# A change to a kernel

A Trainium2 kernel in raw Bass. Each change is traced through the code before it is run; then its result is given, and at the end why.

## The inputs

From the reference program:

~~~python
kernel_name = 'mk_gnn_ffn_d1_gnn_r8_e6b54f'
_drawn_inputs = setup_inputs
def setup_inputs(seed: int=0):
    np.random.seed(seed)
    _w = jnp.asarray
    def _rec_inputs():
        import jax
        import jax.numpy as jnp
        _gk = jax.random.key(seed)
        x = -0.0006008 + 1.001 * jax.random.normal(jax.random.fold_in(_gk, 1), (6250, 256), jnp.float32)
        src = jax.random.randint(jax.random.fold_in(_gk, 2), (100000,), 0, 6250, jnp.int32)
        dst = jax.random.randint(jax.random.fold_in(_gk, 3), (100000,), 0, 6250, jnp.int32)
        _o = jnp.argsort(dst, stable=True)
        src = src[_o]
        dst = dst[_o]
        return (x, src, dst)
    x, src, dst = _rec_inputs()
    def _L0_gnn_setup():
        import jax, jax.numpy as jnp
        import numpy as np
        N_NODES = 1250
        N_EDGES = 40000
        D_IN = 256
        D_OUT = 256
        key = jax.random.key(seed)
        k1, k2, k3, k4 = jax.random.split(key, 4)
        x = jax.random.normal(k1, (N_NODES, D_IN), dtype=jnp.float32)
        edge_index = jax.random.randint(k2, (2, N_EDGES), 0, N_NODES, dtype=jnp.int64)
        weight = jax.random.normal(k3, (2 * D_IN, D_OUT), dtype=jnp.float32) / np.sqrt(2 * D_IN)
        bias = jax.random.normal(k4, (D_OUT,), dtype=jnp.float32)
        return {'x': x, 'edge_index': edge_index, 'weight': weight, 'bias': bias}
    _L0_gnn_all = _L0_gnn_setup()
    _L0_gnn_in = {k: v for k, v in _L0_gnn_all.items() if k in ('weight', 'bias')}
    del _L0_gnn_all
    def _L0_ffn_setup():
        import math
        import jax, jax.numpy as jnp
        import numpy as np
        CAPACITY_FACTOR = 1.25
        key = jax.random.key(seed)
        ks = jax.random.split(key, 5)
        B, L, D, F, E = (8, 1024, 256, 1024, 8)
        h = jax.random.normal(ks[0], (B, L, D), dtype=jnp.float32)
        gate_w = jax.random.normal(ks[1], (D, E), dtype=jnp.float32) * 0.02
        gate_b = jnp.zeros((E,), dtype=jnp.float32)
        w1 = jax.random.normal(ks[2], (E, D, F), dtype=jnp.float32) * (1.0 / math.sqrt(D))
        b1 = jnp.zeros((E, F), dtype=jnp.float32)
        w2 = jax.random.normal(ks[3], (E, F, D), dtype=jnp.float32) * (1.0 / math.sqrt(F))
        b2 = jnp.zeros((E, D), dtype=jnp.float32)
        return {'h': h, 'gate_w': gate_w, 'gate_b': gate_b, 'w1': w1, 'b1': b1, 'w2': w2, 'b2': b2}
    _L0_ffn_all = _L0_ffn_setup()
    _L0_ffn_in = {k: v for k, v in _L0_ffn_all.items() if k in ('gate_w', 'gate_b', 'w1', 'b1', 'w2', 'b2')}
    del _L0_ffn_all
    return {'x': x, 'src': src, 'dst': dst, 'L0_gnn_weight': _L0_gnn_in['weight'], 'L0_gnn_bias': _L0_gnn_in['bias'], 'L0_ffn_gate_w': _L0_ffn_in['gate_w'], 'L0_ffn_gate_b': _L0_ffn_in['gate_b'], 'L0_ffn_w1': _L0_ffn_in['w1'], 'L0_ffn_b1': _L0_ffn_in['b1'], 'L0_ffn_w2': _L0_ffn_in['w2'], 'L0_ffn_b2': _L0_ffn_in['b2']}
def setup_inputs(seed=0):
    import zlib
    import numpy as np
    out = dict(_drawn_inputs(seed))
    spreads = {'L0_ffn_gate_b': (0.0, 0.1), 'L0_ffn_b1': (0.0, 0.8), 'L0_ffn_b2': (0.0, 0.8)}
    factors = {}
    for name, (base, spread) in spreads.items():
        noise = np.random.default_rng([zlib.crc32(name.encode()), seed]).standard_normal(out[name].shape)
        drawn = base * np.exp(spread * noise) if base else spread * noise
        out[name] = jnp.asarray(drawn.astype(out[name].dtype))
    for name, factor in factors.items():
        out[name] = (out[name] * factor).astype(out[name].dtype)
    return out
~~~

## The kernel

This version passes the check below. Parts that the changes do not touch are left out, as marked.

~~~python
import numpy as np
import concourse.bass as bass
from concourse import mybir
from contextlib import ExitStack
FP32 = mybir.dt.float32
BF16 = mybir.dt.bfloat16
I32 = mybir.dt.int32
I16 = mybir.dt.int16
ALU = mybir.AluOpType
ACT = mybir.ActivationFunctionType
AX = mybir.AxisListType.X
P = 128
N = 6250
D = 256
E_EDGES = 100000
NB = -(-N // P)
LAST = N - (NB - 1) * P
TQ = 4
QE = TQ * P
QH = 98
NQ = 2 * QH
QS = 4
FULLQ = E_EDGES // QE
TAIL = E_EDGES - FULLQ * QE
PAD_DST = 16383
XG = 7
XA = 6
LASTA = LAST // 16 * 16
ROWSA = (FULLQ - QH) // 16 * 16
NG = NB // XG
EX = 8
F = 1024
JF = F // P
KD = D // P
CAP = -(-5 * N // (4 * EX))
CH = -(-CAP // P)
SLOTS = CH * P
ROW = 260
C_OFF, C_RSTD, C_GATE, C_NODE = D, D + 1, D + 2, D + 3
EPS = 1e-5
AW = D + 1
TRIPS = NQ // QS
C0 = EX
TABW = 2 * TRIPS + 6
NSLOTS = 2 * TRIPS + EX * CH + 6
RV = EX + 1
DISP_ROWS = EX * SLOTS + P
FAR = 1 << 20
def gnn_moe_layer(nc, x, src, dst, gnn_w, gnn_b, gate_w, gate_b, w1, b1, w2, b2, out):
    ds = bass.ds
    xn_d = nc.dram_tensor("xn_d", (N, D), FP32, kind="Internal").ap()
    disp_d = nc.dram_tensor("disp_d", (DISP_ROWS, ROW), FP32, kind="Internal").ap()
    ctx = ExitStack()
    with ctx:
        def sb(name, shape, dt):
            return ctx.enter_context(nc.sbuf_tensor(name, shape, dt))
        def pb(name, shape):
            return ctx.enter_context(nc.psum_tensor(name, shape, FP32))
        def sem(name):
            return ctx.enter_context(nc.semaphore(name))
        w1_sb = sb("w1_sb", [P, KD, EX * F], FP32)
        w2_sb = sb("w2_sb", [P, JF, EX * D], FP32)
        acc = sb("acc", [P, NB * AW], FP32)
# ... lines 64 to 85 left out
        qtab = sb("qtab", [1, NQ + QS, 2], I16)
# ... lines 87 to 96 left out
        row = sb("row", [P, ROW], FP32)
        slot = sb("slot", [P, 1], I32)
        sm = sb("sm", [P, 32], FP32)
# ... lines 100 to 114 left out
        def carve(flat, at, n):
            return flat[:, at:at + n]
        XW = XG * D
# ... lines 118 to 170 left out
        sel_ready = sem("sel_ready")
        visit_done = sem("visit_done")
        acc_done = sem("acc_done")
# ... lines 174 to 178 left out
        cat_ready = sem("cat_ready")
# ... lines 180 to 185 left out
        stat2_ready = sem("stat2_ready")
        deg_ready = sem("deg_ready")
        ln2_ready = sem("ln2_ready")
# ... lines 189 to 217 left out
        def chunks(t):
            return t - (C0 - 1)
        @block.sync
        def _(sp):
            def load_x(g):
                blocks = XG if g < NG - 1 else XG - 1
                pieces = ((0, 4), (4, XG)) if g == 0 else ((0, blocks),)
                for lo, hi in pieces:
                    sp.dma_start(xin[g][:, lo * D:hi * D].rearrange("p (b d) -> p b d", d=D),
                                 x[ds((g * XG + lo) * P, (hi - lo) * P), :].rearrange("(b p) d -> p b d", p=P)
                                 ).then_inc(xin_rest if lo else xin_in[g], 16)
                if g == NG - 1:
                    for lo, hi in ((0, LASTA), (LASTA, LAST)):
                        sp.dma_start(xin[g][lo:hi, (XG - 1) * D:XG * D], x[(NB - 1) * P + lo:(NB - 1) * P + hi, :]
                                     ).then_inc(xin_in[g], 16)
            def store_xn(g):
                blocks = XG if g < NG - 1 else XG - 1
                sp.dma_start(xn_d[ds(g * (XG * P), blocks * P), :].rearrange("(b p) d -> p b d", p=P),
                             xin[g][:, 0:blocks * D].rearrange("p (b d) -> p b d", d=D)).then_inc(xn_out, 16)
                if g == NG - 1:
                    for lo, hi in ((0, LASTA), (LASTA, LAST)):
                        sp.dma_start(xn_d[(NB - 1) * P + lo:(NB - 1) * P + hi, :],
                                     xin[g][lo:hi, (XG - 1) * D:XG * D]).then_inc(xn_out, 16)
            load_x(0)
            sp.wait_ge(stage_clear, 2)
# ... lines 243 to 249 left out
            def fill_block(i):
                sp.dma_start(disp_d[0:EX * SLOTS, :].rearrange("(e i p) c -> i p e c", p=P, i=CH)[ds(i, 1), :, :, :]
                             .rearrange("i p e c -> p (i e) c"),
                             hid[:, 0:ROW].rearrange("p (a c) -> p a c", a=1).to_broadcast((P, EX, ROW))
                             ).then_inc(fill_out, 16)
# ... lines 255 to 264 left out
            def load_weights(e, half):
                if half == 0:
                    for k in range(KD):
                        sp.dma_start(w1_sb[:, k, ds(e * F, F)],
                                     w1[ds(e, 1), k * P:(k + 1) * P, :].rearrange("e p f -> p (e f)")
                                     ).then_inc(weights_in, 16)
                else:
                    for j in range(0, JF, 4):
                        sp.dma_start(w2_sb[:, j:j + 4, ds(e * D, D)],
                                     w2[ds(e, 1), j * P:(j + 4) * P, :].rearrange("e (j p) f -> p (e j) f", p=P)
                                     ).then_inc(weights_in, 16)
# ... lines 276 to 278 left out
            def next_block(t, known):
                if known is None:
                    sp.load([blk2], ntab[0:1, ds(t, 1)])
                    return sp.snap(sp.snap(blk2, min_val=0, max_val=NB - 2) * P)
                return known * P
            def load_node(t, known=None, rows=P):
                b = next_block(t, known)
                if not (isinstance(t, int) and t == 0):
                    sp.wait_ge(xb_free, t)
                sp.dma_start(xb[0:rows, :], x[ds(b, rows), :]).then_inc(xb_in, 16)
            def load_xs(t):
                sp.sem_inc(sp_turn, 1)
                sp.load(code, ctab[0:1, ds(t, 1), :])
                sp.dma_start(xs[:, :], disp_d[ds(sp.snap(code[0], min_val=0, max_val=EX * SLOTS), P), :]
                             ).then_inc(xs_in, 16)
            def load_ys(t):
                sp.load(code, ctab[0:1, ds(t, 1), :])
                first = sp.snap(code[0], min_val=0, max_val=EX * SLOTS)
                e = sp.snap(code[1], min_val=0, max_val=EX - 1)
                if not isinstance(t, int):
                    sp.wait_ge(res_out, 16 * chunks(t))
                sp.dma_start(ys[:, :], disp_d[ds(first, P), :]).then_inc(ys_in, 16)
                sp.dma_start(b2_b[:, :], b2[ds(e, 1), :].to_broadcast((P, D))).then_inc(ys_in, 16)
            def trip(t, node=True, chunk=True, known=None, rows=P, next_known=None, next_rows=P, next_node=True,
                     weights=False, prev=True):
                if weights:
                    load_weights(t, 0)
                    load_weights(t, 1)
                if node:
                    if known is None:
                        sp.load([blk], ntab[0:1, ds(t, 1)])
                    b = sp.snap(sp.snap(blk, min_val=0, max_val=NB - 2) * P) if known is None else known * P
                    sp.wait_ge(x1_ready, t + 1)
                    sp.dma_start(out[ds(b, rows), :], row[0:rows, 0:D]).then_inc(x1_out, 16)
                    if next_node:
                        load_node(t + 1, next_known, next_rows)
                if chunk:
                    sp.wait_ge(code_ready, chunks(t))
                    sp.wait_ge(xc_ready, chunks(t))
                    if prev:
                        sp.sem_inc(sp_turn, 1)
                        sp.wait_ge(disp_out, 16 * t)
                        sp.wait_ge(x1_out, 16 * t)
                    load_xs(t + 1)
                    load_ys(t)
# ... lines 324 to 361 left out
        def _(pool):
# ... lines 363 to 374 left out
            pool.memset(half3[:, :], 1.5)
            pool.memset(ring[:, :, D:AW], 1.0).then_inc(pool_step, 1)
            pool.wait_ge(pool_step, 1)
            pool.affine_select(out=ident[:, :], in_=ident[:, :], compare_op=ALU.not_equal, fill=1.0,
# ... lines 379 to 412 left out
            def gather(t, k, j):
                if j == 0 and k % 2 == 0:
                    pool.wait_ge(idx_ready, t * 2 + (k // 2 + 1))
                pool.wait_ge(ring_free, (t * QS + k) * TQ + j + 1)
                pool.sem_inc(pool_turn, 1)
                pool.indirect_dma_start(
                    ring[:, (k % 2) * TQ + j, 0:D], None, xn_d[:, :],
                    bass.IndirectOffsetOnAxis(ap=idx[:, k * TQ + j:k * TQ + j + 1], axis=0)
                ).then_inc(gathered[(k % 2) * TQ + j], 16)
            def dispatch(t, rows=P, fill=False):
                pool.wait_ge(x1_out, 16)
                if fill:
                    pool.sem_inc(pool_turn, 1)
                    pool.wait_ge(fill_out, 16 * (t + 1))
                    pool.sem_inc(pool_turn, 1)
                pool.wait_ge(row_ready, t + 1)
                pool.sem_inc(pool_turn, 1)
                pool.indirect_dma_start(
                    disp_d[:, :], bass.IndirectOffsetOnAxis(ap=slot[0:rows, 0:1], axis=0), sent[0:rows, :], None,
                    bounds_check=EX * SLOTS - 1, oob_is_err=False).then_inc(disp_out, 16)
            def results(t):
                pool.wait_ge(res_ready, chunks(t))
                pool.sem_inc(pool_turn, 1)
                pool.indirect_dma_start(
                    out[:, :], bass.IndirectOffsetOnAxis(ap=node_i[:, 0:1], axis=0), ys[:, 0:D], None,
                    bounds_check=N - 1, oob_is_err=False).then_inc(res_out, 16)
            def quad(t, k):
                for j in range(TQ):
                    gather(t, k, j)
            def scatters(t, prev=True, chunk=True, rows=P, fill=False):
                if prev:
                    dispatch(t, rows, fill)
                if chunk:
                    results(t)
# ... lines 447 to 476 left out
        def _(act):
            def rsqrt_start(to, of, tmp, plus=0.0):
                act.activation(tmp, of, ACT.Ln, bias=plus)
                act.drain()
                return act.activation(to, tmp, ACT.Exp, scale=-0.5)
            act.preload_act_table_set("natural_log_exp_and_others")
            act.wait_ge(consts, 1)
            def rstd_start(first, groups):
                lo, hi = first * XG, (first + groups) * XG
                act.wait_ge(var1_ready, first + groups)
                rsqrt_start(nt1[:, lo:hi], mv1[:, 2 * lo + 1:2 * hi:2], ln1[:, lo:hi], eps_t[:, :]
                            ).then_inc(ln1_ready, 1)
# ... lines 489 to 505 left out
            def gather_rows(t, half):
                act.activation(idx[:, half * 2 * TQ:(half + 1) * 2 * TQ].rearrange("p (q j) -> p q j", j=TQ),
                               src_t[:, ds(t * QS + half * 2, 2), :], ACT.Copy).then_inc(idx_ready, 1)
            gather_rows(0, 0)
            act.wait_ge(valid_ready, 1)
            blk = act.alloc_register("node_block")
            code = [act.alloc_register(n) for n in ("chunk_row", "chunk_expert")]
            last, end, t_reg = (act.alloc_register(n) for n in ("last_node_slot", "chunk_end", "slot"))
            def prepare_node(t, known=None):
                if known is None:
                    act.load([blk], ntab[0:1, ds(t, 1)])
                    known = act.snap(blk, min_val=0, max_val=NB - 2)
                act.wait_ge(xb_in, 16 * (t + 1))
                act.wait_ge(deg_ready, t + 1)
                act.activation(cat[:, 0:D], xb[:, :], ACT.Identity, scale=rstd1[:, ds(known, 1)],
                               bias=off1[:, ds(known, 1)])
                act.activation(cat[:, D:2 * D], acc[:, ds(known * AW, D)], ACT.Identity, scale=sm[:, 21:22]
                               ).then_inc(cat_ready, 1)
            def late_trip(t, node=True, prev=True, next_node=True, next_known=None):
                c = chunks(t)
                if prev:
# ... lines 527 to 549 left out
            def chunk_rows(c):
                act.wait_ge(xs_in, 16 * c)
                act.activation(hid[:, 0:D], xs[:, 0:D], ACT.Identity, scale=xs[:, C_RSTD:C_RSTD + 1],
                               bias=xs[:, C_OFF:C_OFF + 1]).then_inc(xc_ready, 1)
            def out_bias(c):
                act.wait_ge(ys_in, 32 * c)
                act.activation(b2_b[:, :], b2_b[:, :], ACT.Identity, scale=ys[:, C_GATE:C_GATE + 1]
                               ).then_inc(bias_ready, 1)
            def exponent(t):
                act.wait_ge(logit_ready, t + 1)
                act.activation(g8[:, 1, :], g8[:, 0, :], ACT.Exp, scale=-1.0, bias=sm[:, 16:17],
                               accum_out=sm[:, 17:18])
                if not isinstance(t, int):
                    act.wait_ge(disp_out, 16 * t)
                act.activation(sent[:, :], row[:, :], ACT.Copy).then_inc(exp_ready, 1)
            def row_norm(t):
                act.wait_ge(z_ready, t + 1)
# ... lines 567 to 578 left out
            def hidden(c, h):
                act.wait_ge(hid_ps, 2 * c - 1 + h)
                act.activation(hid[:, h * 512:(h + 1) * 512], ps_h[:, h * 512:(h + 1) * 512],
                               ACT.Copy).then_inc(hid_ready, 1)
            def relus(c, e):
                for h in range(2):
                    act.wait_ge(hidt_ps, 2 * c - 1 + h)
                    for j in range(h * 4, h * 4 + 4):
                        done = act.activation(hid_t[:, j, :], ps_t[:, j, :], ACT.Relu,
                                              bias=b1_t[:, ds(e * JF + j, 1)])
                    done.then_inc(hidt_ready, 1)
            def next_row(t):
                act.wait_ge(var2_ready, t + 1)
                rsqrt_start(sm[:, 12:13], sm[:, 9:10], sm[:, 11:12], eps_t[:, :]).then_inc(ln2_ready, 1)
                act.wait_ge(stat2_ready, t + 1)
                act.activation(xl[:, :], row[:, 0:D], ACT.Identity, scale=row[:, C_RSTD:C_RSTD + 1],
                               bias=row[:, C_OFF:C_OFF + 1]).then_inc(xl_ready, 1)
            def trip(t, chunk=True, next_known=None):
                c = chunks(t)
                act.wait_ge(xl_ps, t + 1)
                act.activation(cat_t[:, 0:KD, :], ps_a[:, 0:KD, :], ACT.Copy).then_inc(xlt_ready, 1)
                gather_rows(t, 1)
                if chunk:
                    chunk_rows(c)
                    act.load(code, ctab[0:1, ds(t, 1), :])
                    e = act.snap(code[1], min_val=0, max_val=EX - 1)
                act.wait_ge(cat_ps, t + 1)
                act.activation(cat_t[:, :, :], ps_a[:, :, :], ACT.Copy).then_inc(catt_ready, 1)
                if chunk:
                    act.wait_ge(xc_ps, c)
                    act.activation(xc_t, ps_t[:, 0:KD, :], ACT.Copy).then_inc(xct_ready, 1)
                    out_bias(c)
                exponent(t)
                row_norm(t)
                if chunk:
                    hidden(c, 0)
                act.wait_ge(count_ps, t + 1)
                gather_rows(t + 1, 0)
                if chunk:
                    hidden(c, 1)
                    relus(c, e)
                next_row(t)
                prepare_node(t + 1, next_known)
# ... lines 622 to 646 left out
        def _(pe):
# ... lines 648 to 679 left out
            def visit(t, k, s, final, between=()):
                ps = ps_q[s]
                for j in range(TQ):
                    pe.wait_ge(gathered[(k % 2) * TQ + j], 16 * (2 * t + k // 2 + 1))
                    mm = pe.matmul(ps[:, 0:AW], sel[:, s, j, :], ring[:, (k % 2) * TQ + j, 0:AW],
                                   start=(j == 0), stop=(j == TQ - 1), skip_group_check=True)
                    if final:
                        mm.then_inc(ring_free, 1)
                    if j == TQ - 1:
                        if final:
                            mm = pe.matmul(ps[:, AW + 1:AW + 2], ones[:, :], ones[:, 0:1], start=True, stop=True,
                                           skip_group_check=True)
                        mm.then_inc(visit_done, 1)
                    if j < len(between):
                        between[j]()
            def quad(t, k, between):
                pe.reg_mov(b, ends_of[0])
                with pe.While(lambda: pe.snap(b) < pe.snap(ends_of[1])):
                    pe.wait_ge(sel_ready, pe.snap(n) + 1)
                    pe.wait_ge(acc_done, pe.snap(n) + 2)
                    visit(t, k, (k + 1) % 2, False)
                    pe.reg_add(n, n, 1)
                    pe.reg_add(b, b, 1)
                pe.wait_ge(sel_ready, pe.snap(n) + 1)
                pe.wait_ge(acc_done, pe.snap(n) + 1)
                visit(t, k, k % 2, True, between)
                pe.reg_add(n, n, 1)
            def trip(t, quads=True, node=True, prev=True, chunk=True, rows=P):
                c = chunks(t)
                expert = []
                def load_expert():
                    pe.load(code, ctab[0:1, ds(t, 1), :])
                    expert.append(pe.snap(code[1], min_val=0, max_val=EX - 1))
                def load_quad(k):
                    pe.load(ends_of, qtab[0:1, ds(t * QS + k, 1), :])
                def cat_transposes():
                    pe.wait_ge(cat_ready, t + 1)
                    for k in range(2 * KD):
                        last_ = pe.transpose(ps_a[:, k, :], cat[:, k * P:(k + 1) * P], ident[:, :])
                    last_.then_inc(cat_ps, 1)
                def xc_transposes():
                    pe.wait_ge(xc_ready, c)
                    for k in range(KD):
                        last_ = pe.transpose(ps_t[:, k, :], hid[:, k * P:(k + 1) * P], ident[:, :])
                    last_.then_inc(xc_ps, 1)
                def linear(h):
                    if h == 0:
                        pe.wait_ge(catt_ready, t + 1)
                    for k in (2 * h, 2 * h + 1):
                        last_ = pe.matmul(ps_a[:, 0:KD, :], cat_t[:, k, :], gw_sb[:, k, :],
                                          start=(k == 0), stop=(k == 2 * KD - 1))
                    if h == 1:
                        last_.then_inc(z_ready, 1)
                def up(h):
                    if h == 0:
                        pe.wait_ge(xct_ready, c)
                    for k in range(KD):
                        last_ = pe.matmul(ps_h[:, h * 512:(h + 1) * 512], xc_t[:, k, :],
                                          w1_sb[:, k, ds(expert[0] * F + h * 512, 512)],
                                          start=(k == 0), stop=(k == KD - 1))
                    last_.then_inc(hid_ps, 1)
                def hid_transposes(h):
                    pe.wait_ge(hid_ready, 2 * c - 1 + h)
                    for j in range(h * 4, h * 4 + 4):
                        last_ = pe.transpose(ps_t[:, j, :], hid[:, j * P:(j + 1) * P], ident[:, :])
                    last_.then_inc(hidt_ps, 1)
                def down(js):
                    for j in js:
                        if j == 0:
                            pe.wait_ge(y_read, c)
                            if prev:
                                pe.wait_ge(count_read, t + 1)
                        if j % 4 == 0:
                            pe.wait_ge(hidt_ready, 2 * c - 1 + j // 4)
                        last_ = pe.matmul(ps_b[:, 0:D], hid_t[:, j, :], w2_sb[:, j, ds(expert[0] * D, D)],
                                          start=(j == 0), stop=(j == JF - 1))
                    if js[-1] == JF - 1:
                        last_.then_inc(y_ready, 1)
                def xl_transposes():
                    pe.wait_ge(xl_ready, t + 1)
                    for k in range(KD):
                        last_ = pe.transpose(ps_a[:, k, :], xl[:, k * P:(k + 1) * P], ident[:, :])
                    last_.then_inc(xl_ps, 1)
                def gate():
                    pe.wait_ge(xlt_ready, t + 1)
                    for k in range(KD):
                        last_ = pe.matmul(ps_b[:, D + 2 * EX:D + 3 * EX], cat_t[:, k, :], gatew_sb[:, k, :],
                                          start=(k == 0), stop=(k == KD - 1))
                    last_.then_inc(logit_ps, 1)
                def counts():
                    pe.wait_ge(hot_ready, t + 1)
                    if chunk:
                        pe.wait_ge(y_read, c)
                    pe.matmul(ps_b[:, D:D + EX], tri[0:rows, :], hot[0:rows, :], start=True, stop=True)
                    pe.matmul(ps_b[:, D + EX:D + 2 * EX], ones[0:rows, :], hot[0:rows, :],
                              start=True, stop=True).then_inc(count_ps, 1)
                def steps(*parts_):
                    def run():
                        for on, f, *args in parts_:
                            if on:
                                f(*args)
                    return run
# ... lines 782 to 809 left out
            with pe.Fori(C0, TRIPS) as t:
                trip(t)
            pe.load([last], ends[0:1, 0:1])
            pe.reg_mov(t_reg, TRIPS)
            with pe.While(lambda: pe.snap(t_reg) < pe.snap(last) + 1):
                trip(pe.snap(t_reg, min_val=0, max_val=TABW - 2), quads=False)
                pe.reg_add(t_reg, t_reg, 1)
            trip(pe.snap(t_reg, min_val=0, max_val=TABW - 1), quads=False, node=False, rows=LAST)
            pe.reg_add(t_reg, t_reg, 1)
            pe.wait_ge(ends_ready, 1)
            pe.load([end], ends[0:1, 1:2])
            with pe.While(lambda: pe.snap(t_reg) < pe.snap(end)):
                trip(pe.snap(t_reg, min_val=0, max_val=NSLOTS - 1), quads=False, node=False, prev=False)
                pe.reg_add(t_reg, t_reg, 1)
        @block.vector
        def _(dve):
            def half_newton(v, r, to):
                dve.scalar_tensor_tensor(out=to, in0=v, scalar=r, in1=r, op0=ALU.mult, op1=ALU.mult)
                dve.drain()
                return dve.tensor_scalar(to, to, -0.5, 1.5, ALU.mult, ALU.add)
            dve.sem_inc(acc_done, 1)
            def edge_lists():
                dve.memset(src_t[:, NQ:NQ + 3, :], 0)
                dve.memset(dst_t[:, NQ:NQ + 3, :], PAD_DST)
                dve.memset(ps_q[1][:, 0:AW], 0.0)
                dve.wait_ge(stage_f, 1)
                rows = dst_f[0:QH, :].rearrange("p (h e) -> p h e", h=2)
                dve.tensor_reduce(qmm[0:QH, 0:2], rows, AX, ALU.min)
                dve.tensor_reduce(qmm[0:QH, 2:4], rows, AX, ALU.max)
                dve.drain()
                dve.tensor_scalar(qmm[0:QH, :], qmm[0:QH, :], float(N - 1), None, ALU.min)
                dve.drain()
                dve.tensor_copy(qmi[0:QH, :], qmm[0:QH, :])
                dve.drain()
                dve.tensor_scalar(qmi[0:QH, :], qmi[0:QH, :], 7, None, ALU.logical_shift_right)
                dve.drain()
                dve.tensor_copy(qmf[0:QH, :], qmi[0:QH, :]).then_inc(qblocks, 1)
            def quad_table():
                dve.wait_ge(qrow, 1)
                dve.memset(qtab[0:1, NQ:NQ + QS, :], 0)
                dve.tensor_copy(qtab[0:1, 0:NQ, :].rearrange("o q m -> o m q"),
                                ps_b[0:1, 0:4 * QH].rearrange("o (m q) -> o m q", m=2)).then_inc(qtab_ready, 1)
            def slot_tables():
                count, ta, tb, tc = tabs
                dve.memset(ta[:, :], float(NB))
                dve.drain()
                dve.tensor_reduce(ta[:, 0:TRIPS], ps_b[0:1, 0:NQ].rearrange("o (u k) -> o u k", k=QS), AX, ALU.min)
                dve.drain()
                cur, other = ta, tb
                step = 1
                while step < TRIPS:
                    dve.tensor_tensor(other[:, 0:TABW - step], cur[:, 0:TABW - step], cur[:, step:TABW],
                                      ALU.min)
                    dve.tensor_copy(other[:, TABW - step:TABW], cur[:, TABW - step:TABW])
                    dve.drain()
                    cur, other = other, cur
                    step *= 2
                dve.memset(tc[:, 0:2], 0.0)
                dve.tensor_copy(tc[:, 2:TABW], cur[:, 1:TABW - 1])
                dve.drain()
                dve.tensor_tensor(ta[:, 0:TABW], tc[:, 0:TABW], count[:, 0:TABW], ALU.subtract)
                dve.drain()
                cur, other = ta, tb
                step = 1
                while step < TABW:
                    dve.tensor_tensor(other[:, step:TABW], cur[:, step:TABW], cur[:, 0:TABW - step], ALU.min)
                    dve.tensor_copy(other[:, 0:step], cur[:, 0:step])
                    dve.drain()
                    cur, other = other, cur
                    step *= 2
                dve.memset(other[:, 0:1], 0.0)
                dve.tensor_tensor(other[:, 1:TABW], cur[:, 0:TABW - 1], count[:, 0:TABW - 1], ALU.add)
                dve.drain()
                dve.tensor_copy(ntab[:, :], other[:, 0:TABW])
                dve.tensor_scalar(last_f[:, :], other[:, TRIPS + 1:TRIPS + 2], -1.0, float(TRIPS + NB), ALU.mult, ALU.add)
                dve.tensor_tensor(tc[:, 0:TABW - 1], other[:, 1:TABW], other[:, 0:TABW - 1], ALU.subtract)
                dve.memset(tc[:, TABW - 1:TABW], 0.0)
                dve.drain().then_inc(vrow, 1)
                dve.tensor_copy(ends[:, 0:1], last_f[:, :]).then_inc(qtab_ready, 1)
                dve.wait_ge(valid_ps, 1)
                dve.memset(valid[:, 0:1], 0.0)
                dve.tensor_copy(valid[:, 1:TABW], ps_b[:, 0:TABW - 1])
                dve.drain()
                dve.memset(ps_b[:, 0:D], 0.0)
                dve.memset(ps_a[:, :, :], 0.0)
                dve.drain().then_inc(valid_ready, 1)
# ... lines 896 to 909 left out
            def rstds(first, groups):
# ... lines 911 to 921 left out
                dve.scalar_tensor_tensor(out=off1[:, lo:hi], in0=mean, scalar=-1.0, in1=rstd1[:, lo:hi],
                                         op0=ALU.mult, op1=ALU.mult).then_inc(rstd_ready, 1)
            def normal(g):
                for b in range(XA, XG):
                    c = g * XG + b
                    xn = dve.tensor_scalar(xin[g][:, b * D:(b + 1) * D], xin[g][:, b * D:(b + 1) * D],
                                           mv1[:, 2 * c:2 * c + 1], rstd1[:, c:c + 1], ALU.subtract, ALU.mult)
                xn.then_inc(xn_dve, 1)
# ... lines 930 to 946 left out
            dve.wait_ge(edges_copied, 5)
            def select(q, s, b):
                dve.scalar_tensor_tensor(
                    out=sel[:, s, :, :], in0=lane[:, :].rearrange("p (j m) -> p j m", j=1).to_broadcast((P, TQ, P)),
                    scalar=block0[:, ds(b, 1)],
                    in1=dst_t[:, ds(q, 1), :].rearrange("p q j -> p (q j)").rearrange("p (j m) -> p j m", m=1)
                    .to_broadcast((P, TQ, P)),
                    op0=ALU.add, op1=ALU.is_equal).then_inc(sel_ready, 1)
            def add(s, b):
                to = acc[:, ds(b * AW, AW)]
                dve.tensor_tensor(to, to, ps_q[s][:, 0:AW], ALU.add).then_inc(acc_done, 1)
            n = dve.alloc_register("visits")
            b = dve.alloc_register("visit_block")
            pending = dve.alloc_register("pending_block")
            ends_of = [dve.alloc_register("first_block"), dve.alloc_register("last_block")]
            dve.reg_mov(n, 0)
            dve.reg_mov(pending, 0)
            slot_tables()
            dve.drain()
            blk = dve.alloc_register("node_block")
            last, end, t_reg = (dve.alloc_register(m) for m in ("last_node_slot", "chunk_end", "slot"))
            def select_quad(t, k):
                dve.reg_mov(b, ends_of[0])
                with dve.While(lambda: dve.snap(b) < dve.snap(ends_of[1])):
                    to = dve.snap(b, min_val=0, max_val=NB - 1)
                    q = dve.snap(t * QS + k, min_val=0, max_val=NQ)
                    dve.drain()
                    dve.wait_ge(visit_done, dve.snap(n) + 2)
                    select(q, (k + 1) % 2, to)
                    add((k + 1) % 2, dve.snap(pending, min_val=0, max_val=NB - 1))
                    dve.reg_mov(pending, b)
                    dve.reg_add(n, n, 1)
                    dve.reg_add(b, b, 1)
                to = dve.snap(b, min_val=0, max_val=NB - 1)
                q = dve.snap(t * QS + k, min_val=0, max_val=NQ)
                dve.drain()
                dve.wait_ge(visit_done, dve.snap(n) + 1)
                select(q, k % 2, to)
                dve.load(ends_of, qtab[0:1, ds(t * QS + k + 1, 1), :])
            def add_last(t, k):
                dve.wait_ge(visit_done, dve.snap(n) + 2)
                add((k + 1) % 2, dve.snap(pending, min_val=0, max_val=NB - 1))
                dve.reg_mov(pending, b)
                dve.reg_add(n, n, 1)
            def block_of(t, known):
                if known is None:
                    dve.load([blk], ntab[0:1, ds(t, 1)])
                    return dve.snap(blk, min_val=0, max_val=NB - 2)
                return known
            def prepare_node(t, known=None):
                c = block_of(t, known)
                dve.tensor_scalar(sm[:, 21:22], acc[:, ds(c * AW + D, 1)], 1.0, None, ALU.max)
                dve.drain()
                dve.reciprocal(sm[:, 21:22], sm[:, 21:22]).then_inc(deg_ready, 1)
            def chains(*steps):
                steps = [list(c) for c in steps if c]
                for r in range(max([len(c) for c in steps], default=0)):
                    if r:
                        dve.drain()
                    for c in steps:
                        if r < len(c):
                            c[r]()
            def nothing():
                pass
            def finish_row(t):
                def s0():
                    dve.wait_ge(count_ps, t + 1)
                    dve.tensor_tensor(g8[:, 6, :], ps_b[:, D:D + EX], seen[:, :], ALU.add)
                    dve.tensor_scalar(sm[:, 24:25], sm[:, 19:20], float(-SLOTS), float((EX + RV) * SLOTS - 1),
                                      ALU.mult, ALU.add)
                def s1():
                    dve.tensor_tensor(g8[:, 6, :], g8[:, 6, :], hot[:, :], ALU.mult)
                    dve.tensor_tensor(seen[:, :], ps_b[:, D + EX:D + 2 * EX], seen[:, :], ALU.add
                                      ).then_inc(count_read, 1)
                def s2():
                    dve.tensor_reduce(sm[:, 22:23], g8[:, 6, :], AX, ALU.max)
                    dve.wait_ge(exp_ready, t + 1)
                    dve.reciprocal(sent[:, C_GATE:C_GATE + 1], sm[:, 17:18])
                def s3():
                    dve.tensor_scalar(sm[:, 23:24], sm[:, 22:23], float(CAP), float(EX * SLOTS), ALU.is_gt, ALU.mult)
                    dve.tensor_tensor(sm[:, 24:25], sm[:, 22:23], sm[:, 24:25], ALU.add)
                def s4():
                    dve.tensor_tensor(slot[:, :], sm[:, 23:24], sm[:, 24:25], ALU.add).then_inc(row_ready, 1)
                return [s0, s1, s2, s3, s4]
            def new_row(t, known):
                def s0():
                    dve.wait_ge(norm_ready, t + 1)
                    dve.wait_ge(exp_ready, t + 1)
                    dve.wait_ge(x1_out, 16 * (t + 1))
                    dve.scalar_tensor_tensor(out=row[:, 0:D], in0=ps_a[:, 0:KD, :].rearrange("p k d -> p (k d)"),
                                             scalar=sm[:, 6:7], in1=xb[:, :],
                                             op0=ALU.mult, op1=ALU.add).then_inc(xb_free, 1)
                    dve.tensor_copy(row[:, C_NODE:C_NODE + 1], node_id[:, ds(known, 1)])
                def s1():
                    dve.tensor_tensor(row[:, 0:D], row[:, 0:D], gb_sb[:, :], ALU.add).then_inc(x1_ready, 1)
                def s2():
                    dve.bn_stats(bn[:, :], row[:, 0:D])
                def s3():
                    dve.bn_aggr(sm[:, 8:10], bn[:, :]).then_inc(var2_ready, 1)
                def s4():
                    dve.tensor_scalar(sm[:, 10:11], sm[:, 9:10], EPS, None, ALU.add)
                return [s0, s1, s2, s3, s4]
            def normalise_row(t):
                dve.drain()
                dve.wait_ge(ln2_ready, t + 1)
                half_newton(sm[:, 10:11], sm[:, 12:13], sm[:, 13:14])
                dve.tensor_scalar(sm[:, 14:15], sm[:, 8:9], sm[:, 12:13], -1.0, ALU.mult, ALU.mult)
                dve.drain()
                dve.tensor_tensor(row[:, C_RSTD:C_RSTD + 1], sm[:, 13:14], sm[:, 12:13], ALU.mult)
                dve.tensor_tensor(row[:, C_OFF:C_OFF + 1], sm[:, 13:14], sm[:, 14:15], ALU.mult)
                dve.drain().then_inc(stat2_ready, 1)
            def route(t):
                def s0():
                    dve.wait_ge(logit_ps, t + 1)
                    dve.scalar_tensor_tensor(out=g8[:, 0, :], in0=ps_b[:, D + 2 * EX:D + 3 * EX], scalar=-1.0,
                                             in1=gateb_sb[:, :], op0=ALU.mult, op1=ALU.subtract)
                def s1():
                    dve.tensor_reduce(sm[:, 16:17], g8[:, 0, :], AX, ALU.min).then_inc(logit_ready, 1)
                def s2():
                    dve.scalar_tensor_tensor(out=g8[:, 3, :], in0=g8[:, 0, :], scalar=sm[:, 16:17],
                                             in1=rev9[:, :], op0=ALU.is_equal, op1=ALU.mult)
                def s3():
                    dve.tensor_reduce(sm[:, 25:26], g8[:, 3, :], AX, ALU.max)
                def s4():
                    dve.tensor_scalar(hot[:, :], rev9[:, :], sm[:, 25:26], valid[:, ds(t, 1)],
                                      ALU.is_equal, ALU.mult).then_inc(hot_ready, 1)
                    dve.tensor_scalar(sm[:, 19:20], sm[:, 25:26], valid[:, ds(t, 1)], None, ALU.mult)
                return [s0, s1, s2, s3, s4]
            def choose(t, whole=True):
                least = float(P) if whole else 1.0
                have, cand, hit, take, full = (g8[0:1, r, :] for r in (4, 5, 4, 7, 7))
                def s0():
                    dve.scalar_tensor_tensor(out=have, in0=seen[0:1, :], scalar=float(CAP), in1=taken[:, :],
                                             op0=ALU.min, op1=ALU.subtract)
                    if whole:
                        dve.tensor_scalar(full, seen[0:1, :], float(CAP), float(P - 1), ALU.is_ge, ALU.mult)
                def top_up():
                    dve.tensor_tensor(have, have, full, ALU.add)
                def s1():
                    dve.scalar_tensor_tensor(out=cand, in0=have, scalar=least, in1=rev[0:1, :],
                                             op0=ALU.is_ge, op1=ALU.mult)
                def s2():
                    dve.tensor_reduce(sm[0:1, 27:28], cand, AX, ALU.max)
                def s3():
                    dve.tensor_scalar(hit, rev[0:1, :], sm[0:1, 27:28], None, ALU.is_equal)
                    dve.tensor_scalar(sm[0:1, 28:29], sm[0:1, 27:28], 1.0, -1.0, ALU.max, ALU.mult)
                def s4():
                    dve.tensor_tensor(take, hit, taken[:, :], ALU.mult)
                    dve.tensor_scalar(ctab[0:1, ds(t + 1, 1), 1], sm[0:1, 28:29], float(EX), None, ALU.add)
                def s5():
                    dve.tensor_reduce(sm[0:1, 29:30], take, AX, ALU.max)
                    dve.scalar_tensor_tensor(out=taken[:, :], in0=hit, scalar=float(P), in1=taken[:, :],
                                             op0=ALU.mult, op1=ALU.add)
                def s6():
                    dve.scalar_tensor_tensor(out=sm[0:1, 30:31], in0=sm[0:1, 27:28], scalar=float(-SLOTS),
                                             in1=sm[0:1, 29:30], op0=ALU.mult, op1=ALU.add)
                def s7():
                    dve.tensor_scalar(ctab[0:1, ds(t + 1, 1), 0], sm[0:1, 30:31], float(EX * SLOTS), None, ALU.add)
                def s8():
                    dve.sem_inc(code_ready, 1)
                return [s0] + ([top_up] if whole else []) + [s1, s2, s3, s4, s5, s6, s7, s8]
            def result(t, node):
                c = chunks(t)
                y, keep, lim = b2_b, cat[:, 0:D], cat[:, D:2 * D]
                def s0():
                    if node:
                        dve.wait_ge(cat_ps, t + 1)
                    dve.wait_ge(y_ready, c)
                    dve.wait_ge(bias_ready, c)
                    dve.scalar_tensor_tensor(out=y[:, :], in0=ps_b[:, 0:D], scalar=ys[:, C_GATE:C_GATE + 1],
                                             in1=b2_b[:, :], op0=ALU.mult, op1=ALU.add).then_inc(y_read, 1)
                def s2():
                    dve.tensor_scalar(lim, y[:, :], -1e4, 1e4, ALU.max, ALU.min)
                    dve.tensor_tensor(keep, y[:, :], y[:, :], ALU.is_equal)
                def s3():
                    dve.tensor_tensor(lim, lim, keep, ALU.mult)
                def s4():
                    dve.tensor_scalar(keep.bitcast(I32), y[:, :], 0.0, 0.0, ALU.mult, ALU.is_equal)
                def s5():
                    dve.copy_predicated(lim, keep.bitcast(I32), y[:, :])
                    dve.tensor_copy(node_i[:, :], ys[:, C_NODE:C_NODE + 1])
                def s6():
                    dve.tensor_tensor(ys[:, 0:D], lim, ys[:, 0:D], ALU.add)
                def s7():
                    dve.sem_inc(res_ready, 1)
                return [s0, s2, s3, s4, s5, s6, s7]
            def trip(t, known=None, quads=True, node=True, prev=True, chunk=True, next_node=True, next_known=None):
                if known is None:
                    known = dve.snap(blk, min_val=0, max_val=NB - 2)
                if quads:
                    dve.wait_ge(cat_ready, t + 1)
                    add_last(t, 0)
                    select_quad(t, 1)
                    chains(route(t))
                    add_last(t, 1)
                    select_quad(t, 2)
                    if chunk:
                        chains(result(t, node))
                    add_last(t, 2)
                    select_quad(t, 3)
                    chains(new_row(t, known), choose(t) if chunk else [], [nothing] + finish_row(t))
                    add_last(t, 3)
                    normalise_row(t)
                    select_quad(t + 1, 0)
                    prepare_node(t + 1, next_known)
                else:
                    chains(route(t) if prev else [], choose(t, whole=prev) if chunk else [])
                    chains(result(t, node) if chunk else [], finish_row(t) if prev else [])
                    chains(new_row(t, known) if node else [])
                    if node:
                        normalise_row(t)
                        if next_node:
                            prepare_node(t + 1, next_known)
            dve.wait_ge(const_in, 16 * 4)
            prepare_node(0)
            dve.load(ends_of, qtab[0:1, 0:1, :])
            select_quad(dve.snap(n), 0)
            with dve.Fori(0, C0) as t:
                trip(t, chunk=False)
            with dve.Fori(C0, TRIPS) as t:
                trip(t)
            dve.drain()
            dve.wait_ge(visit_done, dve.snap(n) + 2)
            add((NQ - 1) % 2, dve.snap(pending, min_val=0, max_val=NB - 1))
            dve.drain()
            dve.load([last], ends[0:1, 0:1])
            dve.reg_mov(t_reg, TRIPS)
            with dve.While(lambda: dve.snap(t_reg) + 1 < dve.snap(last)):
                trip(dve.snap(t_reg, min_val=TRIPS, max_val=TABW - 4), quads=False)
                dve.reg_add(t_reg, t_reg, 1)
            trip(dve.snap(t_reg, min_val=TRIPS, max_val=TABW - 4), quads=False, next_known=NB - 1)
            dve.reg_add(t_reg, t_reg, 1)
            trip(dve.snap(t_reg, min_val=TRIPS, max_val=TABW - 3), known=NB - 1, quads=False, next_node=False)
# ... lines 1180 to 1206 left out
_INS = ["x", "src", "dst", "L0_gnn_weight", "L0_gnn_bias", "L0_ffn_gate_w", "L0_ffn_gate_b",
        "L0_ffn_w1", "L0_ffn_b1", "L0_ffn_w2", "L0_ffn_b2"]
def kernel(**inputs):
# ... lines 1210 to 1213 left out
    for name in _INS:
        a = np.ascontiguousarray(inputs[name])
        arrays[f"in_{name}"] = a
        args.append(nc.dram_tensor(f"in_{name}", a.shape, mybir.dt.from_np(a.dtype), kind="ExternalInput").ap())
    args.append(nc.dram_tensor("out_0", (N, D), FP32, kind="ExternalOutput").ap())
# ... lines 1219 to 1222 left out
~~~

## The check

Each version is built for the chip and then run in the instruction-level simulator with its race detector on. The run must end, and the outputs must be finite and agree with the reference within bounds. A version can fail by a data race, a semaphore race, a deadlock, NaN or inf, wrong values, a read of memory that it has not written, or a refusal by the build. The simulator fills memory that was never written with NaN and refuses most reads of bytes that still belong to an earlier tile.

## Change 1, to the kernel above

~~~diff
--- before.py
+++ after.py
@@ -695,7 +695,7 @@
             def quad(t, k, between):
                 pe.reg_mov(b, ends_of[0])
                 with pe.While(lambda: pe.snap(b) < pe.snap(ends_of[1])):
-                    pe.wait_ge(sel_ready, pe.snap(n) + 1)
+                    pe.wait_ge(sel_ready, pe.snap(n) + 2)
                     pe.wait_ge(acc_done, pe.snap(n) + 2)
                     visit(t, k, (k + 1) % 2, False)
                     pe.reg_add(n, n, 1)
@@ -823,10 +823,6 @@
                 pe.reg_add(t_reg, t_reg, 1)
         @block.vector
         def _(dve):
-            def half_newton(v, r, to):
-                dve.scalar_tensor_tensor(out=to, in0=v, scalar=r, in1=r, op0=ALU.mult, op1=ALU.mult)
-                dve.drain()
-                return dve.tensor_scalar(to, to, -0.5, 1.5, ALU.mult, ALU.add)
             dve.sem_inc(acc_done, 1)
             def edge_lists():
                 dve.memset(src_t[:, NQ:NQ + 3, :], 0)
@@ -958,36 +954,39 @@
             n = dve.alloc_register("visits")
             b = dve.alloc_register("visit_block")
             pending = dve.alloc_register("pending_block")
-            ends_of = [dve.alloc_register("first_block"), dve.alloc_register("last_block")]
+            ends_of = [[dve.alloc_register(f"first_block{i}"), dve.alloc_register(f"last_block{i}")] for i in range(2)]
             dve.reg_mov(n, 0)
             dve.reg_mov(pending, 0)
             slot_tables()
             dve.drain()
             blk = dve.alloc_register("node_block")
             last, end, t_reg = (dve.alloc_register(m) for m in ("last_node_slot", "chunk_end", "slot"))
-            def select_quad(t, k):
-                dve.reg_mov(b, ends_of[0])
-                with dve.While(lambda: dve.snap(b) < dve.snap(ends_of[1])):
+            def turn(t, k):
+                lo, hi = ends_of[k % 2]
+                dve.reg_mov(b, lo)
+                with dve.While(lambda: dve.snap(b) < dve.snap(hi)):
                     to = dve.snap(b, min_val=0, max_val=NB - 1)
                     q = dve.snap(t * QS + k, min_val=0, max_val=NQ)
                     dve.drain()
+                    if k == 0:
+                        dve.wait_ge(cat_ready, t + 1)
                     dve.wait_ge(visit_done, dve.snap(n) + 2)
                     select(q, (k + 1) % 2, to)
                     add((k + 1) % 2, dve.snap(pending, min_val=0, max_val=NB - 1))
                     dve.reg_mov(pending, b)
                     dve.reg_add(n, n, 1)
                     dve.reg_add(b, b, 1)
-                to = dve.snap(b, min_val=0, max_val=NB - 1)
-                q = dve.snap(t * QS + k, min_val=0, max_val=NQ)
-                dve.drain()
-                dve.wait_ge(visit_done, dve.snap(n) + 1)
-                select(q, k % 2, to)
-                dve.load(ends_of, qtab[0:1, ds(t * QS + k + 1, 1), :])
-            def add_last(t, k):
+                dve.drain()
+                if k == 0:
+                    dve.wait_ge(cat_ready, t + 1)
                 dve.wait_ge(visit_done, dve.snap(n) + 2)
                 add((k + 1) % 2, dve.snap(pending, min_val=0, max_val=NB - 1))
                 dve.reg_mov(pending, b)
                 dve.reg_add(n, n, 1)
+                dve.drain()
+                select(dve.snap(t * QS + k + 1, min_val=0, max_val=NQ), (k + 1) % 2,
+                       dve.snap(ends_of[(k + 1) % 2][1], min_val=0, max_val=NB - 1))
+                dve.load(ends_of[k % 2], qtab[0:1, ds(t * QS + k + 2, 1), :])
             def block_of(t, known):
                 if known is None:
                     dve.load([blk], ntab[0:1, ds(t, 1)])
@@ -995,9 +994,11 @@
                 return known
             def prepare_node(t, known=None):
                 c = block_of(t, known)
-                dve.tensor_scalar(sm[:, 21:22], acc[:, ds(c * AW + D, 1)], 1.0, None, ALU.max)
-                dve.drain()
-                dve.reciprocal(sm[:, 21:22], sm[:, 21:22]).then_inc(deg_ready, 1)
+                def s0():
+                    dve.tensor_scalar(sm[:, 21:22], acc[:, ds(c * AW + D, 1)], 1.0, None, ALU.max)
+                def s1():
+                    dve.reciprocal(sm[:, 21:22], sm[:, 21:22]).then_inc(deg_ready, 1)
+                return [s0, s1]
             def chains(*steps):
                 steps = [list(c) for c in steps if c]
                 for r in range(max([len(c) for c in steps], default=0)):
@@ -1047,14 +1048,18 @@
                     dve.tensor_scalar(sm[:, 10:11], sm[:, 9:10], EPS, None, ALU.add)
                 return [s0, s1, s2, s3, s4]
             def normalise_row(t):
-                dve.drain()
-                dve.wait_ge(ln2_ready, t + 1)
-                half_newton(sm[:, 10:11], sm[:, 12:13], sm[:, 13:14])
-                dve.tensor_scalar(sm[:, 14:15], sm[:, 8:9], sm[:, 12:13], -1.0, ALU.mult, ALU.mult)
-                dve.drain()
-                dve.tensor_tensor(row[:, C_RSTD:C_RSTD + 1], sm[:, 13:14], sm[:, 12:13], ALU.mult)
-                dve.tensor_tensor(row[:, C_OFF:C_OFF + 1], sm[:, 13:14], sm[:, 14:15], ALU.mult)
-                dve.drain().then_inc(stat2_ready, 1)
+                def s0():
+                    dve.wait_ge(ln2_ready, t + 1)
+                    dve.scalar_tensor_tensor(out=sm[:, 13:14], in0=sm[:, 10:11], scalar=sm[:, 12:13],
+                                             in1=sm[:, 12:13], op0=ALU.mult, op1=ALU.mult)
+                    dve.tensor_scalar(sm[:, 14:15], sm[:, 8:9], sm[:, 12:13], -1.0, ALU.mult, ALU.mult)
+                def s1():
+                    dve.tensor_scalar(sm[:, 13:14], sm[:, 13:14], -0.5, 1.5, ALU.mult, ALU.add)
+                def s2():
+                    dve.tensor_tensor(row[:, C_RSTD:C_RSTD + 1], sm[:, 13:14], sm[:, 12:13], ALU.mult)
+                    dve.tensor_tensor(row[:, C_OFF:C_OFF + 1], sm[:, 13:14], sm[:, 14:15], ALU.mult
+                                      ).then_inc(stat2_ready, 1)
+                return [s0, s1, s2]
             def route(t):
                 def s0():
                     dve.wait_ge(logit_ps, t + 1)
@@ -1134,33 +1139,29 @@
                 if known is None:
                     known = dve.snap(blk, min_val=0, max_val=NB - 2)
                 if quads:
-                    dve.wait_ge(cat_ready, t + 1)
-                    add_last(t, 0)
-                    select_quad(t, 1)
+                    turn(t, 0)
                     chains(route(t))
-                    add_last(t, 1)
-                    select_quad(t, 2)
+                    turn(t, 1)
                     if chunk:
                         chains(result(t, node))
-                    add_last(t, 2)
-                    select_quad(t, 3)
+                    turn(t, 2)
                     chains(new_row(t, known), choose(t) if chunk else [], [nothing] + finish_row(t))
-                    add_last(t, 3)
-                    normalise_row(t)
-                    select_quad(t + 1, 0)
-                    prepare_node(t + 1, next_known)
+                    turn(t, 3)
+                    chains(prepare_node(t + 1, next_known), normalise_row(t))
                 else:
                     chains(route(t) if prev else [], choose(t, whole=prev) if chunk else [])
                     chains(result(t, node) if chunk else [], finish_row(t) if prev else [])
                     chains(new_row(t, known) if node else [])
                     if node:
-                        normalise_row(t)
+                        dve.drain()
+                        chains(normalise_row(t))
                         if next_node:
-                            prepare_node(t + 1, next_known)
+                            chains(prepare_node(t + 1, next_known))
             dve.wait_ge(const_in, 16 * 4)
-            prepare_node(0)
-            dve.load(ends_of, qtab[0:1, 0:1, :])
-            select_quad(dve.snap(n), 0)
+            chains(prepare_node(0))
+            for i in range(2):
+                dve.load(ends_of[i], qtab[0:1, i:i + 1, :])
+            select(dve.snap(n), 0, dve.snap(ends_of[0][1], min_val=0, max_val=NB - 1))
             with dve.Fori(0, C0) as t:
                 trip(t, chunk=False)
             with dve.Fori(C0, TRIPS) as t:
~~~

### Trace

1. Hunks in order.
 - PE `quad`: the non-final visit waits `sel_ready` at `snap(n) + 2` instead of `+ 1`.
 - DVE: `half_newton` is removed.
 - DVE: `ends_of` becomes two register pairs. `select_quad` and `add_last` merge into `turn`, touching `sel`, `ps_q`, `acc`, `qtab`, `sel_ready`, `acc_done`, `visit_done` and `cat_ready`.
 - `prepare_node` returns steps (`sm` 21, `deg_ready`).
 - `normalise_row` returns steps (`sm` 10, 12, 13, 14, row columns, `stat2_ready`), and its leading and closing drains go.
 - `trip` is reordered: turns now follow the chains, and `prepare_node` is chained with `normalise_row`. The prologue loads two pairs and issues one bare select.

2. Do the select counts match? The prologue issues one select, so `sel_ready` is 1 with n = 0. In `turn`, non-final visit n is selected as number n + 2, because the final select of this quad came first. PE waits n + 2. After m loop trips the count is n + 1, which the final visit waits for. The closing select makes it (n + 1) + 1 for the incremented n. For quad 0 with one non-final visit: counts are 1, then 2 (visit 0 waits 2), and visit 1 waits 2, already met with its own data present since the prologue. The first PE hunk is exactly what the new order needs.

3. Slots of `sel`. Non-final visits of quad k use (k+1)%2 and the final uses k%2. The prologue fills slot 0 for quad 0; `turn` k fills (k+1)%2 for the final of quad k+1. Could PE still read that slot? Its last user is visit n-1. The initial value of `visit_done` is in unprinted lines. The old `add_last` read visit n-1's sum under `visit_done >= n + 2`, so that wait means visit n-1 is finished. `turn` waits that same value before both the add and the select.

4. PSUM slots. `add((k+1)%2, pending)` reads visit n-1's sum while PE may write the final visit into `ps_q[k % 2]`. Next, non-final visits of quad k+1 write slot k%2 under `acc_done >= n + 2`. The final of quad k+1 writes slot (k+1)%2 under `acc_done >= (n+1) + 1`, which includes this add. At n = 0 the add takes `ps_q[1]`, set to zero by `dve.memset(ps_q[1][:, 0:AW], 0.0)`. No slot is overwritten early.

5. Registers. Pair 0 holds quad 0 and pair 1 quad 1. `turn` k reads pair k%2, uses the other pair's upper end for the next select, then reloads pair k%2 with index k+2. After the loop b equals the upper end, so `pending` names the final visit's block. At t = 48, k = 3: the select index is 196 = NQ, whose `dst_t` columns hold `PAD_DST`; the pair used was loaded from row 196, zero by the `qtab` memset. The load index is 197, below 200. Afterwards `add((NQ - 1) % 2, ...)` adds slot 1, the slot of quad 195.

6. Is the bare `select(dve.snap(n), 0, ...)` accepted with no bounds? The old prologue passed the same snap on to `qtab[0:1, ds(t * QS + k + 1, 1), :]` unbounded, and it built. The value is 0. This seems safe, though there the use was a load.

7. Was `acc` complete when `prepare_node(t + 1)` reads it? Formerly the non-final adds of quad (t+1, 0) came first. The table uses `dve.tensor_copy(tc[:, 2:TABW], cur[:, 1:TABW - 1])`: a block in slot u, where `valid` marks its rows, lies below every first block of trips u-1 and later. Its last edges are in trip u-2, and the pending add of that trip happens in turn(u-1, 0), before prepare_node(u). Slot 49 is prepared at the end of trip 48 on blocks ended by trip 47. Slot 50 is prepared after the epilogue add.

8. ACT reads `acc` and `sm` 21 for `cat` after `deg_ready`. Could a later add collide? In `turn` with k = 0 both the loop and the tail wait `cat_ready >= t + 1` before any add. Turns 1 to 3 follow it. The DVE's last add before `prepare_node` is drained ahead of the closing select.

9. Drains in the stages. `sm` 10 is written in `new_row` and read after turn(t, 3), which drains; the late path has an explicit `dve.drain()`. Round 0 writes `sm` 13 and 14, round 1 updates 13, round 2 reads both, with `chains` draining between. The reciprocal of `sm` 21 sits one drain after its input.

10. `stat2_ready` now rides on the second of two writes rather than a drain. ACT reads both C_RSTD and C_OFF. The Trainium skill's PSUM page describes the VectorE queue as strict FIFO and engine-attached updates as firing on completion; the first write is ahead in the pipe. `quad_table` signals a memset plus copy on `qtab` in the same way. No DVE instruction reads those row columns.

11. Is `half_newton` used elsewhere? Part of `rstds` is left out. Its statistics span several columns (`lo:hi`), whereas `scalar=r` takes one column per partition, so it is an unlikely user. The unseen lines do not carry the verdict.

12. Deadlock is the main question: non-final selects of quad k now come after the chain preceding `turn(t, k)`. For k = 2, `result(t)` waits `cat_ps`, and if PE places `cat_transposes` in quad 2's final visit, a non-final visit of quad 2 would never be selected. Similarly for quad 1 and `gate`. The placement in PE `trip` is unprinted. Do quads 1 and 2 have non-final visits? A block receives on average 100000 · 128 / 6250 = 2048 edges, exactly four quads of 512. So boundary j lies near edge 2048·j, the start of trip j. Its deviation has standard deviation at most sqrt(100000)/2 = 158, so reaching 512 takes over three deviations. Boundaries thus fall in quad 3 or quad 0, and a non-final visit in quad 1 or 2 is improbable.

13. Quad 3: its turn now follows `new_row`, `choose` and `finish_row`, needing z, count and exponent signals. ACT performs `exponent`, `row_norm`, the count wait and `relus` before `down` can finish. Likely the PE steps behind the z, count and exponent signals already precede quad 3 in chunk trips, and one `trip` body serves the others.

14. Quad 0: non-final visits need `cat_ready(t + 1)`, hence ACT's `prepare_node(t)`. That needs `stat2_ready`, `deg_ready` and `xb_in`, all supplied by trip t-1 work (`normalise_row`, `prepare_node`, SP's `load_node`). The old non-final select already followed ACT's `ln2_ready`. Final selects are issued earlier than before, so PE has nothing else to wait for.

15. Weighing. Counts, slots, tables and drains agree. The riskiest new access is the early select into `sel[(k+1)%2]`, closed by `dve.wait_ge(visit_done, dve.snap(n) + 2)`. The residual risk is a hang if a block boundary strays into quad 1 or 2, or an unseen use of the removed helper. The forecast is that the version should pass.

Verdict before the run: it passes the check (chance of passing: 80 in 100).

### Result

The version passed the check. It also gave the right result on a Trainium2 chip.

## Why change 1 passed

A near version failed with a data race:

~~~text
RaceCondition: Single-core race (core 0)
READ(acc) without proper synchronization with prior op WRITE(acc) which is DVE instruction #214, but this READ is only synchronized with DVE instructions through #213.
Prior Instruction I-4015 : DVE TensorTensor out=[dt.float32@acc_set:R[DVE_tmp_4020][[12593, 128], [1, 257]]] in=[dt.float32@acc_set:R[DVE_tmp_4020][[12593, 128], [1, 257]], dt.float32@ps_q0_set:[[512, 128], [1, 257]]] op=AluOpType.add  update:S[acc_done]++1
[cut]
~~~

From that version to this one:

~~~diff
--- before.py
+++ after.py
@@ -969,4 +969,6 @@
                     q = dve.snap(t * QS + k, min_val=0, max_val=NQ)
                     dve.drain()
+                    if k == 0:
+                        dve.wait_ge(cat_ready, t + 1)
                     dve.wait_ge(visit_done, dve.snap(n) + 2)
                     select(q, (k + 1) % 2, to)
@@ -976,8 +978,11 @@
                     dve.reg_add(b, b, 1)
                 dve.drain()
+                if k == 0:
+                    dve.wait_ge(cat_ready, t + 1)
                 dve.wait_ge(visit_done, dve.snap(n) + 2)
                 add((k + 1) % 2, dve.snap(pending, min_val=0, max_val=NB - 1))
                 dve.reg_mov(pending, b)
                 dve.reg_add(n, n, 1)
+                dve.drain()
                 select(dve.snap(t * QS + k + 1, min_val=0, max_val=NQ), (k + 1) % 2,
                        dve.snap(ends_of[(k + 1) % 2][1], min_val=0, max_val=NB - 1))
@@ -1135,5 +1140,4 @@
                     known = dve.snap(blk, min_val=0, max_val=NB - 2)
                 if quads:
-                    dve.wait_ge(cat_ready, t + 1)
                     turn(t, 0)
                     chains(route(t))
~~~

The weak point is `turn(t, 3)` followed by `chains(prepare_node(t + 1, next_known), normalise_row(t))`. The add updates `acc`, and `prepare_node` then reads `acc[:, ds(c * AW + D, 1)]` on the same engine. `chains` drains only between rounds, so nothing in round 0 orders that read. What does is the new `dve.drain()` between the `reg_add` of `n` and the closing `select`.

The near version lacks that drain. The other lines that differ only move the `cat_ready` wait from before `turn(t, 0)` to just before its adds, so they put nothing between the add of `turn(t, 3)` and the read. The message names the writer: an add taking `ps_q0` and updating `acc_done`, with the reader synchronized only through DVE #213, one short of #214. Slot 0 means k is 1 or 3. The message is cut before the reader. Likely it is `prepare_node`'s `tensor_scalar` after `turn(t, 3)`, because in-loop adds and the add of `turn(t, 1)` meet another drain before `acc` is next touched.

The rule comes from the message and the Trainium skill: VectorE program order does not make a same-engine read after write safe, and a drain instruction waits for the engine to go idle. The skill's VectorE page also reports that one intervening DVE op removed the stale read it measured, and `select` stands between here. The near version was not run on a chip, so whether it would go wrong there is not known.

The trace in hindsight. The forecast was right. Step 8 decided it: "The DVE's last add before `prepare_node` is drained ahead of the closing select". Step 15 ranked the early `sel` write as riskier, but the near version's run points at this `acc` read.

Step 4 is false in one number: "non-final visits of quad k+1 write slot k%2 under `acc_done >= n + 2`". With n as quad k's final visit, as that step uses it, PE's counter is then n + 1, so the wait is for n + 3. The slot is still safe.

Steps 12 and 13 rested on the unprinted PE placement, step 11 on unprinted `rstds`, step 3 partly on the unprinted start of `visit_done`, and step 6 on a guess about bounds. The pass settles the hang doubt for these inputs, the helper's use and the build doubt.

To carry over. When VectorE work is regrouped so that a read of a buffer moves close behind an add into it, check for an explicit drain or semaphore wait between the two, since a helper that drains only between its rounds leaves its first round uncovered.
